# A change to a kernel

A Trainium2 kernel in raw Bass. Each change is traced through the code before it is run; then its result is given, and at the end why.

## The inputs

From the reference program:

~~~python
kernel_name = 'mk_decoder_postln_d1_seqx_r8_08af9e'
~~~

The reference program's inputs, by name, type and shape:

~~~text
x: float32 [2, 256, 512]
ctx_4096: float32 [2, 512, 512]
L0_attn_A_log: float32 [512, 16]
L0_attn_D: float32 [512]
L0_attn_x_proj_w: float32 [48, 512]
L0_attn_dt_proj_w: float32 [512, 16]
L0_attn_dt_proj_b: float32 [512]
L0_xattn_Wq: float32 [512, 4096]
L0_xattn_Wk: float32 [512, 1024]
L0_xattn_Wv: float32 [512, 1024]
L0_xattn_Wo: float32 [4096, 512]
L0_xattn_q_norm_w: float32 [128]
L0_xattn_k_norm_w: float32 [128]
L0_ffn_W_gate: float32 [512, 8]
L0_ffn_b_gate: float32 [8]
L0_ffn_W_e: float32 [8, 512, 512]
L0_ffn_b_e: float32 [8, 512]
~~~

## The kernel

This version passes the check below. Parts that the changes do not touch are left out, as marked.

~~~python
import concourse.bass as bass
from concourse import mybir
from contextlib import ExitStack
fp32 = mybir.dt.float32
fp16 = mybir.dt.float16
u32 = mybir.dt.uint32
ALU = mybir.AluOpType
ACT = mybir.ActivationFunctionType
AX = mybir.AxisListType
P = 128
NB, SX, SC, DM = 2, 256, 512, 512
NT = NB * SX
TT = NT // P
CT = NB * SC // P
HC = DM // P
NS, DTR = 16, 16
NCH = 4
NPC = NS // NCH
KVH, HD, GRP = 8, 128, 4
KX = SX
KL = SC + SX
KT = KL // P
# ... lines 23 to 29 stand in the diff
PIECES = 8 + CT + 8
PC_K, PC_V = 0, 12
PC_C = (8, 16)
SLOT_LD = 4
def decoder_layer(nc, xT, pieces, wx, wdt, dtb, alog, dskip, qnw, knw, wa, wb,
                  wg, bg, be, scratch, out):
    ctx = ExitStack()
    with ctx:
        def sb(name, shape, dt=fp32):
            return ctx.enter_context(nc.sbuf_tensor(name, shape, dt))
        def sem(name):
            return ctx.enter_context(nc.semaphore(name))
        class Arena:
            def __init__(self, name, kbytes):
                self.t, self.at, self.size = sb(name, [P, kbytes * 256]), 0, kbytes * 256
# ... lines 45 to 51 left out
        kTc = [sb(f"kTc_{s}", [P, KVH, NB * SC], fp16) for s in ("hi", "lo")]
        Vc = [sb(f"Vc_{s}", [P, CT, KVH * HD], fp16) for s in ("hi", "lo")]
# ... lines 54 to 72 left out
        ssq = sb("ssq", [P, GRP, TT])
        cq = sb("cq", [P, GRP, TT])
# ... lines 75 to 77 left out
        RA = Arena("RA", 48)
        pc = [RA.view(PIECES * 256, fp16).rearrange("p (k n) -> p k n", k=PIECES) for _ in range(2)]
        RA.again()
        q = [RA.view(GRP * NT // 2, fp16).rearrange("p (h n) -> p h n", h=GRP) for _ in range(2)]
        sqq = RA.view(NT)
        pt = [[RA.view(KL // 2, fp16).rearrange("p (k n) -> p k n", k=KT) for _ in range(2)] for _ in range(2)]
        oT = [RA.view(GRP * NT // 2, fp16).rearrange("p (h n) -> p h n", h=GRP) for _ in range(2)]
        be_s = RA.view(NE * DM).rearrange("p (e n) -> p e n", e=NE)
        zb = [RA.view(DM) for _ in range(2)]
        rb = [RA.view(DM) for _ in range(2)]
        RB = Arena("RB", 84)
        Bb = RB.view(NS * SX).rearrange("p (n t) -> p n t", n=NS)
        Cb = RB.view(NS * SX).rearrange("p (n t) -> p n t", n=NS)
        xT_s = RB.view(HC * NT).rearrange("p (c t) -> p c t", c=HC)
        dA = [RB.view(NPC * SX) for _ in range(2)]
        W = [RB.view(NPC * SX) for _ in range(NCH)]
        stg = [RB.view(DM) for _ in range(SLOT_LD)]
        dt_s = RB.view(NB * HC * SX).rearrange("p (j t) -> p j t", j=NB * HC)
        kn = [RB.view(DM) for _ in range(2)]
        u_s = Vc[1][:, CT - 1, 0:512].bitcast(fp32)
        wdt_s, xp_s, wx_s = kn[0], kn[1], u_s[:, 0:HC * 48].rearrange("p (c r) -> p c r", c=HC)
        dA_all = RB.t[:, 2 * NS * SX + HC * NT:2 * NS * SX + HC * NT + 2 * NPC * SX]
        x1_all = x1[:, :, :].rearrange("p t n -> p (t n)")
# ... lines 101 to 106 stand in the diff
        Vx = [RB.view(TT * 512, fp16).rearrange("p (k n) -> p k n", k=TT) for _ in range(2)]
        xh = [RB.view(HC * NT // 2, fp16).rearrange("p (c t) -> p c t", c=HC) for _ in range(2)]
        wA = [RB.view(HC * DM // 2, fp16).rearrange("p (c n) -> p c n", c=HC) for _ in range(2)]
        wA_f = RB.view(HC * DM).rearrange("p (c n) -> p c n", c=HC)
        wB = [RB.view(HC * DM // 2, fp16).rearrange("p (c n) -> p c n", c=HC) for _ in range(2)]
        wB_f = RB.view(HC * DM).rearrange("p (c n) -> p c n", c=HC)
        Pb_at = RB.at
        Pb = [RB.view(KL) for _ in range(4)]
        RB.at = Pb_at
        x2T = RB.view(HC * NT).rearrange("p (c t) -> p c t", c=HC)
        lgt, top, wsel, wtmp = (RB.view(TT * NE).rearrange("p (t e) -> p t e", t=TT) for _ in range(4))
        tix = RB.view(TT * NE, u32).rearrange("p (t e) -> p t e", t=TT)
        tixf = RB.view(TT * 2).rearrange("p (t e) -> p t e", t=TT)
        def pb(name, banks):
            return ctx.enter_context(nc.psum_tensor(name, [P, banks * 512], fp32))
        PS = [pb("PS0", 2), pb("PS1", 2)]
        PTT, PO, PG = pb("PTT", 2), pb("PO", 1), pb("PG", 1)
        kvp = [PS[0][:, 0:512], PS[0][:, 512:1024], PO[:, :], PG[:, :]]
        ktp = [PS[1][:, 0:512], PS[1][:, 512:1024]]
        yp = PTT[:, :].rearrange("p (t n) -> p t n", t=2)[:, :, 0:P]
# ... lines 127 to 138 stand in the diff
            "a_ld", "a_hi", "a_split", "b_ld", "b_hi", "b_split",
            "s_mm", "mx_done", "negb_done", "exp_done", "rl_done", "norm_done", "t_done", "pt_hi", "pt_lo", "pv_done",
            "o_hi", "o_lo", "wo_mm", "wo_add", "q_mm", "q_hi", "q_sq", "q_lo", "ss_mm", "ss_read", "cq_done",
            "lg_mm", "lg_b", "lg_top", "lg_ix", "lg_f", "lg_eq", "lg_w", "f_mm", "z_done", "relu_done", "acc_done",
            "o_dma", "pool_waited")}
        x_ld = [sem(f"x_ld{c}") for c in range(HC)]
        pc_ld = [sem(f"pc_ld{k}") for k in range(SLOT_LD)]
        bc_ld = [sem(f"bc_ld{c}") for c in range(NCH)]
        N_SMALL = 8
        block = ctx.enter_context(nc.Block())
        def bc_chunk(b, c):
            for dst, row in ((Bb, 0), (Cb, NS)):
                src = scratch[row + c * NPC:row + (c + 1) * NPC, b * SX:(b + 1) * SX]
                nc.sync.dma_start(dst[:, c * NPC:(c + 1) * NPC, :], src.partition_broadcast(P)).then_inc(bc_ld[c], 16)
        @block.sync
        def _(sp):
            for c in range(HC):
                sp.dma_start(xT_s[:, c, :], xT[c * P:(c + 1) * P, :]).then_inc(x_ld[c], 16)
            def piece(i, k):
                sp.dma_start(stg[k], pieces[i * SLOT_LD + k, :, :]).then_inc(pc_ld[k], 16)
            for k in range(SLOT_LD):
                piece(0, k)
            def refill(i):
                for k in range(SLOT_LD):
                    sp.wait_ge(S["split_v"] if k < 2 else S["split_p"], 2 * i - 1 + k % 2)
# ... lines 164 to 174 left out
            with sp.Fori(4, PIECES // SLOT_LD) as i:
# ... lines 176 to 179 left out
            sp.wait_ge(S["r_ev"], NB * HC + 1)
            sp.dma_start(wA_f, wa[0]).then_inc(S["a_ld"], 16)
            sp.dma_start(wB_f, wb[0]).then_inc(S["b_ld"], 16)
            sp.wait_ge(S["kv_mm"], 4 * (CT + TT))
            sp.dma_start(be_s, be.partition_broadcast(P)).then_inc(S["ld_be"], 16)
            with sp.Fori(1, KVH + NE // 2) as i:
# ... lines 186 to 194 left out
        def _(pool):
            pool.memset(ident[:, :], 0.0).then_inc(S["const_ready"], 1)
            pool.wait_ge(S["const_ready"], 1)
            pool.affine_select(out=ident[:, :], in_=ident[:, :], compare_op=ALU.not_equal, fill=1.0, base=0,
                               pattern=[[-1, P]], channel_multiplier=1).then_inc(S["const_ready"], 1)
            pool.memset(ones[:, :], 1.0).then_inc(S["const_ready"], 1)
            pool.memset(half[:, :], -0.5).then_inc(S["const_ready"], 1)
            for e in range(NE):
                pool.memset(iot[:, e:e + 1], float(e)).then_inc(S["const_ready"], 1)
            def waited():
                pool.sem_inc(S["pool_waited"], 1)
            def hi_lo(src, hi, lo, s_hi, n, s_lo):
                pool.tensor_scalar(hi, src, 1.0, 1.0, ALU.mult, ALU.mult).then_inc(s_hi, 1)
                pool.wait_ge(s_hi, n + 1)
                pool.tensor_tensor(lo, src, hi, ALU.subtract).then_inc(s_lo, 1)
# ... lines 210 to 215 stand in the diff
                pool.wait_ge(S["k_sq"], 2 * j + 2)
                waited()
                pool.tensor_scalar(rk[:, :], ssk[:, :], 1.0 / HD, RMS_EPS, ALU.mult, ALU.add).then_inc(S["rk_tmp"], 1)
                pool.wait_ge(S["rk_tmp"], j + 1)
                pool.tensor_tensor(rk[:, :], rk[:, :], half[:, :], ALU.pow).then_inc(S["k_r"], 1)
            def scan_step(b, i, first=False):
                j = i + HC * b
                pool.tensor_tensor(u_s, dt_s[:, j, :], xT_s[:, i, b * SX:(b + 1) * SX], ALU.mult)\
                    .then_inc(S["u_ready"], 1)
                for c in range(NCH):
                    pool.wait_ge(bc_ld[c], 32 * (b + 1))
                    if c == 0:
                        pool.wait_ge(S["u_ready"], j + 1)
                    if c % 2:
                        pool.wait_ge(S["y_mm"], 2 * j + c // 2 + 1)
                    elif not first:
                        pool.wait_ge(S["pair_added_v"] if c else S["pair_added_p"], j)
                    ub = u_s.unsqueeze(1).broadcast_to([P, NPC, SX])
                    pool.tensor_tensor(W[c].rearrange("p (n t) -> p n t", n=NPC), Bb[:, c * NPC:(c + 1) * NPC, :],
                                       ub, ALU.mult).then_inc(S["dBx_ready"], 1)
# ... lines 236 to 242 left out
            def w_piece(s, i, c, free=None):
# ... lines 244 to 249 left out
                pool.tensor_scalar(w[0][:, c, :], f[:, c, :], 1.0, 1.0, ALU.mult, ALU.mult).then_inc(S[h], 1)
                pool.wait_ge(S[h], 4 * i + c + 1)
                last = pool.tensor_tensor(w[1][:, c, :], f[:, c, :], w[0][:, c, :], ALU.subtract)
                if c == HC - 1:
                    last.then_inc(S[sp_], 1)
            def ln_rstd(m):
                h = 2 * (m % 2)
                pool.wait_ge(S["ln_mv"], 2 * (m + 1))
                pool.tensor_scalar(rstd[:, h:h + 2], mv[:, h:h + 2, 1], LN_EPS, 1.0, ALU.add, ALU.mult)\
# ... lines 259 to 264 left out
            scan_step(0, 0, first=True)
            with pool.Fori(1, HC) as i:
                scan_step(0, i)
            pool.wait_ge(S["dt_ready"], 2)
            with pool.Fori(0, HC) as i:
                scan_step(1, i)
            ln_rstd(0)
            ln_rstd(1)
            rk_of(CT)
            pool.wait_ge(S["y_mm"], 2 * NB * HC + 2)
            for c in range(HC):
                w_piece(0, 0, c)
            with pool.Fori(CT + 1, CT + TT) as j:
                rk_of(j)
            def cq_of(n):
# ... lines 280 to 286 stand in the diff
                if not (first and s == 0):
                    pool.wait_ge(S["rl_done"], n)
                    k = (s - 1) % SLOTS
                    waited()
                    pool.tensor_scalar(Pb[(s - 1) % 4], Pb[(s - 1) % 4], rl[:, k:k + 1], 1.0, ALU.mult, ALU.mult)\
# ... lines 292 to 298 stand in the diff
                if s in B_AT:
                    w_piece(1, g, B_AT.index(s), (S["wo_mm"], 4 * g) if s == B_AT[0] and not first else None)
            def body(g, first=False, final=False):
                for s in range(SLOTS):
                    slot(g, s, first)
                    if not final and s in SS_AT[:2]:
                        cq_of((g + 1, SS_AT.index(s)))
            body(0, first=True)
            with pool.Fori(1, KVH - 1) as g:
                body(g)
            body(KVH - 1, final=True)
            slot(KVH, 0, last=True)
            ln_rstd(2)
            ln_rstd(3)
            pool.wait_ge(S["wo_mm"], 4 * KVH)
            for c in range(HC):
                w_piece(1, KVH, c)
            with pool.Fori(1, NE // 2) as k:
# ... lines 317 to 322 left out
        @block.scalar
        def _(act):
            act.dma_start(wx_s, wx.rearrange("(c p) r -> p c r", p=P)).then_inc(S["ld_wx"], 16)
            small = [(wdt_s[0:DTR, :], wdt), (dtb_s[:, :], dtb),
                     (A_s[:, :], alog), (dsk_s[:, :], dskip), (qkw[:, :], qnw), (knw_s[:, :], knw),
                     (wg_s[:, :, :], wg.rearrange("(c p) e -> p c e", p=P)), (bg_s[:, :], bg.partition_broadcast(P))]
            assert len(small) == N_SMALL
            for dst, src in small:
                act.dma_start(dst, src).then_inc(S["ld_small"], 16)
            act.wait_ge(S["xp_mm"], 1)
            act.activation(xp_s[0:48, :], PS[1][0:48, 512:1024], ACT.Copy).then_inc(S["xp_sb"], 1)
            act.wait_ge(S["ld_small"], 16 * N_SMALL)
            act.activation(A_s[:, :], A_s[:, :], ACT.Exp).then_inc(S["A_exp"], 1)
            for b in range(NB):
                act.wait_ge(S["dtl_mm"], HC * (b + 1))
# ... lines 338 to 354 stand in the diff
                i = j[1]
                j = j[0]
                act.wait_ge(S["h_ready"], NCH * j + c + 1)
                for n in range(NPC):
                    last = act.activation(dA[c % 2][:, n * SX + 1:(n + 1) * SX], dt_s[:, j, 1:SX],
                                          ACT.Exp, scale=A_s[:, bass.ds(i * NS + c * NPC + n, 1)])
                last.then_inc(S["dA_ready"], 1)
            def k_square(j, blk):
                act.wait_ge(S["kv_mm"], 4 * j + blk + 1)
                act.wait_ge(S["k_tr"], 2 * j + blk + 1)
                for h in range(4):
                    last = act.activation(kn[blk][:, h * HD:(h + 1) * HD], kvp[blk][:, h * HD:(h + 1) * HD], ACT.Square,
                                          accum_out=ssk[:, 4 * blk + h:4 * blk + h + 1])
                last.then_inc(S["k_sq"], 1)
            def k_high(j, blk, dst):
                act.wait_ge(S["k_tr"], 2 * j + blk + 3)
                act.activation(dst, ktp[blk].rearrange("p (h t) -> p h t", h=4), ACT.Copy, scale=qkw[:, 0:1])\
                    .then_inc(S["k_hi"], 1)
            def v_high(j, blk, dst):
                act.wait_ge(S["kv_mm"], 4 * j + 2 + blk + 1)
                act.activation(dst, kvp[2 + blk], ACT.Copy).then_inc(S["v_hi"], 1)
            act.wait_ge(S["qkw_ready"], 2)
            act.wait_ge(S["dt_ready"], 1)
# ... lines 378 to 383 stand in the diff
                    k_high(j, k, kTc[0][:, 4 * k:4 * k + 4, bass.ts(j, P)])
            def scan_step(b, i, former):
                j = i + HC * b
# ... lines 387 to 392 stand in the diff
                act.activation(xd[:, :], xT_s[:, i, b * SX:(b + 1) * SX], ACT.Copy, scale=dsk_s[:, bass.ds(i, 1)])\
                    .then_inc(S["xd_ready"], 1)
# ... lines 395 to 401 stand in the diff
            with act.Fori(1, HC) as i:
                scan_step(0, i, (0, i - 1))
            act.wait_ge(S["dt_ready"], 2)
            scan_step(1, 0, (0, HC - 1))
            with act.Fori(1, HC) as i:
                scan_step(1, i, (1, i - 1))
            y_evac(1, HC - 1)
            ctx_k_high(1, HC - 1)
            def xT_high(m, wide):
                for c in range(2):
                    bank = xtb[m % 2][c].rearrange("p (c t) -> p c t", c=2)
                    part = (slice(None), slice(2 * c, 2 * c + 2), slice(m % 2 * SX, (m % 2 + 1) * SX))
                    act.wait_ge(S["xT_tr"], 2 * m + c + 1)
                    if wide:
                        act.activation(x2T[part], bank, ACT.Copy).then_inc(S["xT_f"], 1)
                    act.activation(xh[0][part], bank, ACT.Copy).then_inc(S["xT_hi"], 1)
            def kv_high(t):
                j = t + CT
# ... lines 420 to 427 left out
            with act.Fori(1, TT) as t:
                kv_high(t)
            def q_evac(g, h, bank=PG, first=False):
                n = 4 * g + h
                act.wait_ge(S["q_mm"], n + 1)
                act.activation(q[0][:, h, :], bank[:, :], ACT.Copy).then_inc(S["q_hi"], 1)
# ... lines 434 to 436 left out
            def slot(g, s, first=False, final=False):
                n = SLOTS * g + s
                if not (first and s < 2):
                    act.wait_ge(S["t_done"], n - 1)
                    if not (first and s < 4):
                        act.wait_ge(S["pv_done"], n - 3)
                    act.activation(pt[s % 2][0], PTT[:, 0:KL].rearrange("p (k n) -> p k n", k=KT), ACT.Copy)\
                        .then_inc(S["pt_hi"], 1)
                act.wait_ge(S["negb_done"], n + 1)
                if not (first and s < 4):
                    act.wait_ge(S["t_done"], n - 3)
                h, t = s // 4, s % 4
                act.activation(Pb[s % 4], PS[s % 2][:, 0:KL], ACT.Exp, scale=cq[:, h, t:t + 1],
                               bias=negb[:, s:s + 1], accum_out=lsum[:, s:s + 1]).then_inc(S["exp_done"], 1)
                if s % 4 == 2 and not (first and s == 2):
                    h = (s // 4 - 1) % 4
                    act.wait_ge(S["pv_done"], n - 2)
# ... lines 454 to 465 stand in the diff
            with act.Fori(1, KVH - 1) as g:
                for s in range(SLOTS):
                    slot(g, s)
            for s in range(SLOTS):
                slot(KVH - 1, s, final=True)
            for s in range(3):
                n = SLOTS * KVH + s
                if s < 2:
                    act.wait_ge(S["t_done"], n - 1)
                    act.wait_ge(S["pv_done"], n - 3)
                    act.activation(pt[s % 2][0], PTT[:, 0:KL].rearrange("p (k n) -> p k n", k=KT), ACT.Copy)\
                        .then_inc(S["pt_hi"], 1)
                else:
                    act.wait_ge(S["pv_done"], n - 2)
                    act.activation(oT[0][:, 3, :], PO[:, :], ACT.Copy).then_inc(S["o_hi"], 1)
            xT_high(2, True)
            xT_high(3, True)
            def relu(ep, u, t, first=False):
                J = 8 * ep + 4 * u + t
                act.wait_ge(S["z_done"], J + 1)
                if not (first and u == 0 and t < 2):
                    act.wait_ge(S["acc_done"], J - 1)
                act.activation(rb[t % 2], zb[t % 2], ACT.Relu, scale=wsel[:, t, bass.ds(2 * ep + u, 1)])\
                    .then_inc(S["relu_done"], 1)
            act.wait_ge(S["lg_w"], 1)
            for u in range(2):
                for t in range(TT):
                    relu(0, u, t, first=True)
            with act.Fori(1, NE // 2) as ep:
                for u in range(2):
                    for t in range(TT):
                        relu(ep, u, t)
        @block.vector
# ... lines 499 to 506 stand in the diff
            dve.tensor_tensor(qkw[:, :], qkw[:, :], knw_s[:, :], ALU.mult).then_inc(S["qkw_ready"], 1)
            dve.tensor_scalar(dsk_s[:, :], dsk_s[:, :], 1.0, None, ALU.add).then_inc(S["qkw_ready"], 1)
            def splits(i):
                split(i, 0)
                split(i, 1)
            splits(0)
            splits(1)
            dve.wait_ge(S["A_exp"], 1)
            dve.tensor_scalar(A_s[:, :], A_s[:, :], -1.0, None, ALU.mult).then_inc(S["A_ready"], 1)
            def sp_error(b):
                dve.wait_ge(S["sp_exp"], b + 1)
                dve.tensor_scalar(sp_u[b], sp_e[b], 1.0, None, ALU.add).then_inc(S["sp_v"], 1)
                dve.wait_ge(S["sp_v"], b + 1)
                dve.scalar_tensor_tensor(sp_u[b], sp_u[b], -1.0, sp_e[b], ALU.add, ALU.subtract).then_inc(S["sp_diff"], 1)
            def sp_positive(b):
                for c in range(HC):
# ... lines 523 to 532 stand in the diff
                dve.wait_ge(S["sp_max"], HC * (b + 1))
# ... lines 534 to 548 stand in the diff
                dve.tensor_tensor(kn[blk].rearrange("p (h d) -> p h d", h=4), kvp[blk].rearrange("p (h d) -> p h d", h=4),
                                  rk[:, 4 * blk:4 * blk + 4].unsqueeze(2).broadcast_to([P, 4, HD]), ALU.mult).then_inc(S["k_n"], 1)
            def k_low(j, blk, hi, lo):
                dve.wait_ge(S["k_hi"], 2 * j + blk + 1)
                dve.scalar_tensor_tensor(lo, ktp[blk].rearrange("p (h t) -> p h t", h=4), qkw[:, 0:1], hi,
                                         ALU.mult, ALU.subtract).then_inc(S["k_lo"], 1)
            def v_low(j, blk, hi, lo):
                dve.wait_ge(S["v_hi"], 2 * j + blk + 1)
                dve.tensor_tensor(lo, kvp[2 + blk], hi, ALU.subtract).then_inc(S["v_lo"], 1)
            def ctx_k_low(b, i, blk):
                j = i + HC * b
                k_low(j, blk, *[kTc[w][:, 4 * blk:4 * blk + 4, bass.ts(j, P)] for w in range(2)])
            def scan_step(b, i, former):
                j = i + HC * b
                vd = [[Vc[w][:, j, 512 * k:512 * k + 512] for w in range(2)] for k in range(2)]
                def scan(c):
                    dve.wait_ge(S["dA_ready"], NCH * j + c + 1)
                    dve.wait_ge(S["dBx_ready"], NCH * j + c + 1)
                    dve.tensor_tensor_scan(W[c], dA[c % 2], W[c], 0.0, ALU.mult, ALU.add).then_inc(S["h_ready"], 1)
                    dve.wait_ge(S["h_ready"], NCH * j + c + 3)
                    dve.tensor_tensor(W[c], W[c], Cb[:, c * NPC:(c + 1) * NPC, :].rearrange("p n t -> p (n t)"),
                                      ALU.mult).then_inc(S["g_ready"], 1)
                scan(0)
                if not former:
                    sp_positive(1)
                scan(1)
                if former:
                    ctx_k_low(*former, 0)
# ... lines 577 to 579 left out
                if former:
                    ctx_k_low(*former, 1)
                else:
                    splits(4)
# ... lines 584 to 586 left out
                if not former:
                    splits(5)
# ... lines 589 to 593 left out
            with dve.Fori(1, HC) as i:
# ... lines 595 to 601 left out
            def apply_norm(m):
                dve.wait_ge(S["ln_mv"], 2 * m + 2)
                dve.wait_ge(S["ln_rstd"], m + 1)
                for t in range(m % 2 * 2, m % 2 * 2 + 2):
                    dve.tensor_scalar(x1[:, t, :], x1[:, t, :], mv[:, t, 0:1], rstd[:, t:t + 1],
                                      ALU.subtract, ALU.mult).then_inc(S["ln_x"], 1)
            def xT_low(m):
                for c in range(2):
# ... lines 610 to 612 left out
                    dve.tensor_tensor(xh[1][part], bank, xh[0][part], ALU.subtract).then_inc(S["xT_lo"], 1)
            def kv_low(t):
                j = t + CT
# ... lines 616 to 623 left out
            with dve.Fori(1, HC) as i:
# ... lines 625 to 629 left out
            dve.wait_ge(S["r_ev"], NB * HC + 1)
# ... lines 631 to 634 left out
            with dve.Fori(1, TT) as t:
                kv_low(t)
            def q_low(g, h, bank=PG):
                dve.wait_ge(S["q_hi"], 4 * g + h + 1)
                dve.wait_ge(S["q_sq"], 4 * g + h + 1)
                dve.tensor_tensor(q[1][:, h, :], bank[:, :], q[0][:, h, :], ALU.subtract).then_inc(S["q_lo"], 1)
            def ss_evac(g, h, bank=PG):
                dve.wait_ge(S["ss_mm"], 4 * g + h + 1)
                dve.tensor_scalar(ssq[:, h, :], bank[:, 0:TT], HD * RMS_EPS, None, ALU.add).then_inc(S["ss_read"], 1)
            def pt_low(n, s):
                dve.wait_ge(S["pt_hi"], n - 1)
                dve.tensor_tensor(pt[s % 2][1], PTT[:, 0:KL].rearrange("p (k n) -> p k n", k=KT), pt[s % 2][0],
                                  ALU.subtract).then_inc(S["pt_lo"], 1)
            def o_low(n, h):
                dve.wait_ge(S["o_hi"], n)
                dve.tensor_tensor(oT[1][:, h, :], PO[:, :], oT[0][:, h, :], ALU.subtract).then_inc(S["o_lo"], 1)
            def wo_add(g, t, bank=PG):
                dve.wait_ge(S["wo_mm"], 4 * g + t + 1)
                dve.tensor_tensor(x1[:, t, :], x1[:, t, :], bank[:, :], ALU.add).then_inc(S["wo_add"], 1)
            def recip(n, s):
                dve.wait_ge(S["exp_done"], n)
                k = (s - 1) % SLOTS
                dve.reciprocal(rl[:, k:k + 1], lsum[:, k:k + 1]).then_inc(S["rl_done"], 1)
            def slot(g, s, first=False, final=False):
                n = SLOTS * g + s
                if not (first and s == 0):
                    recip(n, s)
                dve.wait_ge(S["s_mm"], n + 1)
                dve.reduce_max(mx[:, s:s + 1], PS[s % 2][:, 0:KL], AX.X).then_inc(S["mx_done"], 1)
                if s % 4 == 0:
                    dve.wait_ge(S["cq_done"], 4 * g + s // 4 + 1)
                dve.wait_ge(S["mx_done"], n + 1)
                dve.scalar_tensor_tensor(negb[:, s:s + 1], mx[:, s:s + 1], -1.0, cq[:, s // 4, s % 4:s % 4 + 1],
# ... lines 668 to 688 stand in the diff
            for s in range(SLOTS):
                slot(0, s, first=True)
            with dve.Fori(1, KVH - 1) as g:
                for s in range(SLOTS):
                    slot(g, s)
            for s in range(SLOTS):
                slot(KVH - 1, s, final=True)
            recip(SLOTS * KVH, 0)
            for s in range(2):
                pt_low(SLOTS * KVH + s, s)
            o_low(4 * KVH, 3)
            for b in range(NB):
                for t in range(2 * b, 2 * b + 2):
                    wo_add(KVH - 1, t, fbank[t])
                if b == 0:
                    dve.wait_ge(S["wo_add"], 4 * KVH - 2)
                    stats(2)
            apply_norm(2)
            dve.wait_ge(S["wo_add"], 4 * KVH)
# ... lines 708 to 712 left out
            for t in range(TT):
                dve.wait_ge(S["lg_mm"], TT)
                dve.tensor_tensor(lgt[:, t, :], PO[:, t * NE:(t + 1) * NE], bg_s[:, :], ALU.add)\
# ... lines 716 to 725 left out
            for t in range(TT):
                dve.tensor_scalar(wsel[:, t, :], iot[:, :], tixf[:, t, 0:1], 0.5, ALU.is_equal, ALU.mult)\
                    .then_inc(S["lg_eq"], 1)
                dve.tensor_scalar(wtmp[:, t, :], iot[:, :], tixf[:, t, 1:2], 0.5, ALU.is_equal, ALU.mult)\
# ... lines 730 to 749 left out
            def experts(ep, final=False):
                for u in range(2):
                    for t in range(TT):
# ... lines 753 to 756 left out
                        if final and u == 1 and t == 2:
                            dve.wait_ge(S["acc_done"], J)
                            stats(4)
            with dve.Fori(1, NE // 2 - 1) as ep:
                experts(ep)
            experts(NE // 2 - 1, final=True)
# ... lines 763 to 768 left out
        def _(pe):
# ... lines 770 to 776 left out
            for b in range(NB):
# ... lines 778 to 782 left out
            def kv_block(j, blk, src, w0):
                if blk < 2:
                    pe.wait_ge(S["k_n"], 2 * j + blk + 1)
                else:
                    pe.wait_ge(S["v_lo"], 2 * j + blk - 1)
                m = 0
                for a, w in PASS:
                    for c in range(HC):
                        last = pe.matmul(kvp[blk], src(a, c), pc[w][:, w0 + c, :], start=(m == 0), stop=(m == 11))
                        m += 1
                last.then_inc(S["kv_mm"], 1)
            def k_transpose(j, blk):
                pe.wait_ge(S["k_n"], 2 * j + blk + 3)
                pe.wait_ge(S["k_lo"], 2 * j + blk + 1)
                for h in range(4):
                    last = pe.transpose(ktp[blk][:, h * P:(h + 1) * P], kn[blk][:, h * P:(h + 1) * P], ident[:, :])
                last.then_inc(S["k_tr"], 1)
# ... lines 800 to 813 left out
            pe.sem_inc(S["v_lo"], 2)
# ... lines 815 to 819 left out
            for b in range(NB):
                with pe.Fori(0, HC) as i:
                    j = i + HC * b
                    def src(a, c):
                        return pc[a][:, PC_C[b] + j, c * P:(c + 1) * P]
                    def splits(groups):
                        pe.wait_ge(S["split_v"], 2 * groups)
                        pe.wait_ge(S["split_p"], 2 * groups)
                    splits((3, 6)[b])
                    kv_block(j, 0, src, PC_K)
                    kv_block(j, 1, src, PC_K + 4)
                    splits((4, 6)[b])
                    kv_block(j, 2, src, PC_V)
                    splits((5, 6)[b])
                    pe.wait_ge(S["sp_max"], 2 * HC)
                    kv_block(j, 3, src, PC_V + 4)
                    y_sum(b, i, 0)
                    y_sum(b, i, 1)
                    k_transpose(j, 0)
                    k_transpose(j, 1)
            def xT_transpose(m):
                pe.wait_ge(S["ln_x"], 2 * m + 2)
                for c in range(HC):
                    for t in range(2):
                        last = pe.transpose(xtb[m % 2][c // 2][:, c % 2 * SX + t * P:c % 2 * SX + (t + 1) * P],
# ... lines 845 to 851 stand in the diff
                kv_block(j, 0, src, PC_K)
# ... lines 853 to 869 stand in the diff
                m = 0
                for w, a in PASS:
                    for c in range(HC):
                        last = pe.matmul(bank[:, :], wA[w][:, c, h * HD:(h + 1) * HD], xh[a][:, c, :],
                                         start=(m == 0), stop=(m == 11))
                        m += 1
                last.then_inc(S["q_mm"], 1)
            def ss_job(g, h, bank=PG):
                pe.wait_ge(S["q_sq"], 4 * g + h + 1)
                pe.wait_ge(S["q_lo"], 4 * g + h + 1)
                for t in range(TT):
                    last = pe.matmul(bank[:, t:t + 1], sqq[:, t * P:(t + 1) * P], ones[:, :], start=True, stop=True)
                last.then_inc(S["ss_mm"], 1)
            def wo_job(g, t, bank=PG, heads=range(GRP)):
                for h in heads:
# ... lines 885 to 887 left out
                    if t == 0 and h == GRP - 1:
                        pe.wait_ge(S["o_lo"], 4 * g + 4)
                    for a, w in PASS:
                        last = pe.matmul(bank[:, :], oT[a][:, h, t * P:(t + 1) * P], wB[w][:, h, :],
                                         start=(h == 0 and (a, w) == PASS[0]),
                                         stop=(h == GRP - 1 and (a, w) == PASS[-1]))
                if GRP - 1 in heads:
                    last.then_inc(S["wo_mm"], 1)
            def scores(g, s, n, first):
# ... lines 897 to 900 left out
                if t == 0:
                    pe.wait_ge(S["q_lo"], 4 * g + h + 1)
# ... lines 903 to 909 left out
            def probs_T(s, n, first):
# ... lines 911 to 913 left out
                for k in range(KT):
                    last = pe.transpose(PTT[:, k * P:(k + 1) * P], Pb[(s - 2) % 4][:, k * P:(k + 1) * P], ident[:, :])
                last.then_inc(S["t_done"], 1)
            def values(g, s, n, first):
# ... lines 918 to 920 left out
                pe.wait_ge(S["pt_lo"], n - 2)
                if t == 0 and not (first and s == 3):
                    pe.wait_ge(S["o_lo"], 4 * g + k4 // 4)
                m = 0
                for w, a in PASS:
                    for k in range(KT):
                        v = Vc[w][:, b * 4 + k, bass.ts(g, HD)] if k < 4 else Vx[w][:, b * 2 + k - 4, bass.ts(g, HD)]
                        last = pe.matmul(PO[:, t * P:(t + 1) * P], v, pt[(s - 3) % 2][a][:, k, :],
                                         start=(m == 0), stop=(m == 3 * KT - 1))
                        m += 1
                last.then_inc(S["pv_done"], 1)
            def slot(g, s, first=False, final=False):
                n = SLOTS * g + s
                scores(g, s, n, first)
                if not (first and s < 2):
# ... lines 936 to 973 stand in the diff
                for s in range(SLOTS):
                    slot(g, s)
            for s in range(SLOTS):
                slot(KVH - 1, s, final=True)
            for s in range(3):
                n = SLOTS * KVH + s
                if s < 2:
                    probs_T(s, n, False)
                values(KVH - 1, s, n, False)
                if s < 2:
                    pe.wait_ge(S["exp_done"], n - 1)
                    for t in (2 * s, 2 * s + 1):
                        wo_job(KVH - 1, t, fbank[t], range(GRP - 1))
            for t in range(TT):
                wo_job(KVH - 1, t, fbank[t], (GRP - 1,))
            xT_transpose(2)
            def logits():
                pe.wait_ge(S["xT_f"], 4)
                pe.wait_ge(S["xT_lo"], 6)
                for t in range(TT):
                    for c in range(HC):
                        last = pe.matmul(PO[:, t * NE:(t + 1) * NE], x2T[:, c, t * P:(t + 1) * P], wg_s[:, c, :],
                                         start=(c == 0), stop=(c == HC - 1))
                    last.then_inc(S["lg_mm"], 1)
            def expert(ep, u, first=False):
                pe.wait_ge(S[("a_split", "b_split")[u]], KVH + 1 + ep)
                w = (wA, wB)[u]
                for t in range(TT):
                    if first and u == 0:
                        pe.wait_ge(S["wo_add"], 4 * KVH)
# ... lines 1004 to 1019 left out
            with pe.Fori(1, NE // 2) as ep:
# ... lines 1021 to 1024 left out
def kernel(x, ctx_4096, L0_attn_A_log, L0_attn_D, L0_attn_x_proj_w, L0_attn_dt_proj_w, L0_attn_dt_proj_b,
# ... lines 1026 to 1036 left out
    ctx_t = a(ctx_4096).reshape(CT, P, HC, P).transpose(0, 3, 2, 1)
    ctx_t = ctx_t.reshape(CT, P, DM)
    pieces = np.concatenate([wk.transpose(0, 2, 1, 3).reshape(8, P, DM), ctx_t[:CT // 2],
                             wv.transpose(0, 2, 1, 3).reshape(8, P, DM), ctx_t[CT // 2:]])
    wq = chunked(L0_xattn_Wq, GRP * HD)
    wo = a(L0_xattn_Wo).reshape(KVH, GRP, HD, DM).transpose(0, 2, 1, 3)
# ... lines 1043 to 1066 left out
    return np.asarray(r.results[0]["out"]).reshape(NB, SX, DM)
~~~

## The check

Each version is built for the chip and then run in the instruction-level simulator with its race detector on. The run must end, and the outputs must be finite and agree with the reference within bounds. A version can fail by a data race, a semaphore race, a deadlock, NaN or inf, wrong values, a read of memory that it has not written, or a refusal by the build. The simulator fills memory that was never written with NaN and refuses most reads of bytes that still belong to an earlier tile.

## Change 1, to the kernel above

~~~diff
--- before.py
+++ after.py
@@ -23,7 +23,7 @@
 SLOTS = GRP * TT
 WO_AT = (3, 4, 5, 6)
 Q_AT = (11, 13, 15, 1)
-SS_AT = (12, 14, 0, 2)
+SS_AT = (12, 14, 0, 7)
 A_AT, B_AT = (3, 4, 6, 8), (10, 11, 13, 15)
 NE = 8
 RMS_EPS, LN_EPS = 1e-6, 1e-5
@@ -101,6 +101,7 @@
         HW = HC * SX
         sp_e = [dA_all[:, 0:HW], x1_all[:, 0:HW]]
         sp_l = [dA_all[:, HW:2 * HW], x1_all[:, HW:2 * HW]]
+        sp_r = [Vc[1][:, 2 + 2 * b:4 + 2 * b, :].rearrange("p k n -> p (k n)").bitcast(fp32) for b in range(NB)]
         sp_u = [Vc[0][:, 4 + 2 * b:6 + 2 * b, :].rearrange("p k n -> p (k n)").bitcast(fp32) for b in range(NB)]
         RB.again()
         kTx = [RB.view(KVH * NT // 2, fp16).rearrange("p (h n) -> p h n", h=KVH) for _ in range(2)]
@@ -127,12 +128,12 @@
         dtp = [[PTT[:, c * SX:(c + 1) * SX] for c in range(HC)],
                [PS[1][:, 512:768], PS[1][:, 768:1024], PG[:, 0:SX], PG[:, SX:2 * SX]]]
         xtb = [[PO[:, :], PG[:, :]], [PTT[:, 0:512], PTT[:, 512:1024]]]
-        q0b = [PO[:, :], PTT[:, 0:512], PTT[:, 512:1024], PG[:, :]]
+        q0b = [PTT[:, 0:512], PTT[:, 512:1024], PO[:, :]]
         fbank = [PS[0][:, 0:512], PS[0][:, 512:1024], PS[1][:, 0:512], PS[1][:, 512:1024]]
         S = {n: sem(n) for n in (
             "ld_wx", "ld_small", "ld_be", "const_ready", "xp_mm", "xp_sb", "bc_out", "dtl_mm", "sp_abs",
             "sp_exp", "sp_ln", "sp_diff", "sp_max", "sp_inv", "sp_v", "A_exp", "A_ready", "qkw_ready", "split_v", "split_p", "dt_ready",
-            "split_hi_v", "split_hi_p",
+            "split_hi_v", "split_hi_a", "split_hi_p",
             "zero_ready", "xd_ready", "u_ready", "dA_ready", "dBx_ready", "h_ready", "g_ready", "pair_added_v", "pair_added_p", "y_mm",
             "r_ev", "kv_mm", "k_sq", "rk_tmp", "k_r", "k_n", "k_tr", "k_hi", "k_lo", "v_hi", "v_lo",
             "ln_st", "ln_mv", "ln_eps", "ln_rstd", "ln_x", "xT_tr", "xT_hi", "xT_lo", "xT_f",
@@ -210,6 +211,11 @@
             def split(i):
                 for k in (2, 3):
                     pool.wait_ge(pc_ld[k], 16 * i + 16)
+                    if i >= 3:
+                        pool.wait_ge(S["split_hi_a"], SLOT_LD * (i - 3) + k + 1)
+                        pool.tensor_tensor(pc[1][:, i * SLOT_LD + k, :], stg[k], pc[0][:, i * SLOT_LD + k, :],
+                                           ALU.subtract).then_inc(S["split_p"], 1)
+                        continue
                     hi_lo(stg[k], pc[0][:, i * SLOT_LD + k, :], pc[1][:, i * SLOT_LD + k, :],
                           S["split_hi_p"], 2 * i + k - 2, S["split_p"])
             def rk_of(j):
@@ -280,7 +286,7 @@
                 h = n[1]
                 pool.wait_ge(S["ss_read"], 4 * n[0] + h + 1)
                 pool.tensor_tensor(cq[:, h, :], ssq[:, h, :], half[:, 0:TT], ALU.pow).then_inc(S["cq_done"], 1)
-            for h in range(GRP - 1):
+            for h in range(2):
                 cq_of((0, h))
             def slot(g, s, first=False, last=False):
                 n = SLOTS * g + s
@@ -292,7 +298,7 @@
                         .then_inc(S["norm_done"], 1)
                 if last:
                     return
-                if s in SS_AT[2:] and not (first and s == SS_AT[2]):
+                if s in SS_AT[2:]:
                     cq_of((g, SS_AT.index(s)))
                 if s in A_AT:
                     w_piece(0, g + 1, A_AT.index(s), (S["q_mm"], 4 * g + 4) if s == A_AT[0] else None)
@@ -338,17 +344,13 @@
                 for c in range(HC):
                     act.activation(dt_s[:, HC * b + c, :], dtp[b][c], ACT.Abs, bias=dtb_s[:, c:c + 1])\
                         .then_inc(S["sp_abs"], 1)
-            for b in range(NB):
                 act.wait_ge(S["sp_abs"], HC * (b + 1))
                 act.activation(sp_e[b], flat(dt_s[:, HC * b:HC * b + HC, :]), ACT.Exp, scale=-1.0)\
                     .then_inc(S["sp_exp"], 1)
-            for b in range(NB):
                 act.wait_ge(S["sp_exp"], b + 1)
                 act.activation(sp_l[b], sp_e[b], ACT.Ln, bias=1.0).then_inc(S["sp_ln"], 1)
-            for b in range(NB):
                 act.wait_ge(S["sp_ln"], b + 1)
-                act.wait_ge(S["sp_diff"], b + 1)
-                act.activation(sp_e[b], sp_l[b], ACT.Exp, scale=-1.0).then_inc(S["sp_inv"], 1)
+                act.activation(sp_r[b], sp_l[b], ACT.Exp, scale=-1.0).then_inc(S["sp_inv"], 1)
             act.wait_ge(S["A_ready"], 1)
             act.wait_ge(S["zero_ready"], 2)
             def exps(j, c):
@@ -378,6 +380,10 @@
             def y_evac(b, i):
                 act.wait_ge(S["y_mm"], 2 * (i + HC * b) + 4)
                 act.activation(x1[:, 2 * b:2 * b + 2, bass.ts(i, P)], yp, ACT.Copy).then_inc(S["r_ev"], 1)
+            def split_high(i):
+                for k in range(SLOT_LD):
+                    act.wait_ge(pc_ld[k], 16 * i + 16)
+                    act.activation(pc[0][:, i * SLOT_LD + k, :], stg[k], ACT.Copy).then_inc(S["split_hi_a"], 1)
             def ctx_k_high(b, i):
                 j = i + HC * b
                 for k in range(2):
@@ -387,6 +393,8 @@
                 vd = [Vc[0][:, j, 512 * k:512 * k + 512] for k in range(2)]
                 exps((j, i), 0)
                 exps((j, i), 1)
+                if not former:
+                    split_high(3)
                 if former:
                     y_evac(*former)
                     ctx_k_high(*former)
@@ -395,7 +403,11 @@
                 k_square(j, 0)
                 exps((j, i), 2)
                 k_square(j, 1)
+                if not former:
+                    split_high(4)
                 exps((j, i), 3)
+                if not former:
+                    split_high(5)
                 v_high(j, 0, vd[0])
                 v_high(j, 1, vd[1])
             scan_step(0, 0, None)
@@ -454,12 +466,12 @@
                     if s > 2 and not first:
                         act.wait_ge(S["wo_mm"], 4 * g)
                     act.activation(oT[0][:, h, :], PO[:, :], ACT.Copy).then_inc(S["o_hi"], 1)
-                if s == Q_AT[3] and not first:
+                if s == Q_AT[3]:
                     q_evac(g, 3)
                 if s in Q_AT[:3] and not final:
                     q_evac(g + 1, Q_AT.index(s))
             act.wait_ge(S["kv_mm"], 4 * (CT + TT))
-            for h in range(GRP):
+            for h in range(GRP - 1):
                 q_evac(0, h, q0b[h], first=True)
             for s in range(SLOTS):
                 slot(0, s, first=True)
@@ -499,8 +511,11 @@
         def _(dve):
             def split(i, k):
                 dve.wait_ge(pc_ld[k], 16 * i + 16)
-                dve.tensor_copy(pc[0][:, i * SLOT_LD + k, :], stg[k]).then_inc(S["split_hi_v"], 1)
-                dve.wait_ge(S["split_hi_v"], 2 * i + k + 1)
+                if i < 3:
+                    dve.tensor_copy(pc[0][:, i * SLOT_LD + k, :], stg[k]).then_inc(S["split_hi_v"], 1)
+                    dve.wait_ge(S["split_hi_v"], 2 * i + k + 1)
+                else:
+                    dve.wait_ge(S["split_hi_a"], SLOT_LD * (i - 3) + k + 1)
                 dve.tensor_tensor(pc[1][:, i * SLOT_LD + k, :], stg[k], pc[0][:, i * SLOT_LD + k, :], ALU.subtract)\
                     .then_inc(S["split_v"], 1)
             dve.wait_ge(S["ld_small"], 16 * N_SMALL)
@@ -523,10 +538,10 @@
                     dve.tensor_scalar(dt_s[:, HC * b + c, :], dtp[b][c], dtb_s[:, c:c + 1], 0.0, ALU.add, ALU.max)\
                         .then_inc(S["sp_max"], 1)
             def sp_sum(b):
-                e, l, u = sp_e[b], sp_l[b], sp_u[b]
+                r, l, u = sp_r[b], sp_l[b], sp_u[b]
                 d = flat(dt_s[:, HC * b:HC * b + HC, :])
                 dve.wait_ge(S["sp_inv"], b + 1)
-                dve.tensor_tensor(u, u, e, ALU.mult).then_inc(S["sp_v"], 1)
+                dve.tensor_tensor(u, u, r, ALU.mult).then_inc(S["sp_v"], 1)
                 dve.wait_ge(S["sp_v"], NB + 2 * b + 1)
                 dve.tensor_tensor(l, l, u, ALU.subtract).then_inc(S["sp_v"], 1)
                 dve.wait_ge(S["sp_v"], NB + 2 * b + 2)
@@ -534,15 +549,15 @@
                 dve.tensor_tensor(d, d, l, ALU.add).then_inc(S["dt_ready"], 1)
             sp_error(0)
             dve.wait_ge(S["sp_exp"], 1)
-            splits(2)
             sp_positive(0)
-            sp_error(1)
             sp_sum(0)
             dve.wait_ge(S["dt_ready"], 1)
             for k in range(2):
                 z = dA[k].rearrange("p (n t) -> p n t", n=NPC)[:, :, 0:1]
                 dve.memset(z, 0.0).then_inc(S["zero_ready"], 1)
             dve.sem_inc(S["h_ready"], 2)
+            splits(2)
+            sp_error(1)
             splits(3)
             def k_norm(j, blk):
                 dve.wait_ge(S["k_r"], j + 1)
@@ -668,21 +683,20 @@
                                          ALU.mult, ALU.mult).then_inc(S["negb_done"], 1)
                 if not (first and s < 2):
                     pt_low(n, s)
+                if s in SS_AT[2:]:
+                    ss_evac(g, SS_AT.index(s))
+                if s in SS_AT[:2] and not final:
+                    ss_evac(g + 1, SS_AT.index(s))
                 if s % 4 == 2 and not (first and s == 2):
                     o_low(4 * g + s // 4, (s // 4 - 1) % 4)
-                if s in SS_AT[2:] and not (first and s == SS_AT[2]):
-                    ss_evac(g, SS_AT.index(s), q0b[3] if first else PG)
                 if s in WO_AT and not first:
                     wo_add(g - 1, WO_AT.index(s))
-                if s == Q_AT[3] and not first:
+                if s == Q_AT[3]:
                     q_low(g, 3)
-                if not final:
-                    if s in Q_AT[:3]:
-                        q_low(g + 1, Q_AT.index(s))
-                    if s in SS_AT[:2]:
-                        ss_evac(g + 1, SS_AT.index(s))
+                if s in Q_AT[:3] and not final:
+                    q_low(g + 1, Q_AT.index(s))
             dve.wait_ge(S["kv_mm"], 4 * (CT + TT))
-            for h in range(GRP):
+            for h in range(GRP - 1):
                 q_low(0, h, q0b[h])
                 if h:
                     ss_evac(0, h - 1, q0b[h - 1])
@@ -845,7 +859,7 @@
                                             x1[:, m % 2 * 2 + t, c * P:(c + 1) * P], ident[:, :])
                     if c % 2:
                         last.then_inc(S["xT_tr"], 1)
-            def kv_tile(t):
+            def kv_products(t):
                 def src(a, c):
                     return xh[a][:, c, bass.ts(t, P)]
                 j = t + CT
@@ -853,17 +867,20 @@
                 kv_block(j, 1, src, PC_K + 4)
                 kv_block(j, 2, src, PC_V)
                 kv_block(j, 3, src, PC_V + 4)
-                k_transpose(j, 0)
-                k_transpose(j, 1)
+            def kv_transposes(t):
+                k_transpose(t + CT, 0)
+                k_transpose(t + CT, 1)
             pe.wait_ge(S["v_lo"], 2 * CT + 2)
             xT_transpose(0)
             pe.wait_ge(S["xT_lo"], 2)
-            kv_tile(0)
+            kv_products(0)
             pe.wait_ge(S["r_ev"], NB * HC + 1)
             xT_transpose(1)
+            kv_transposes(0)
             pe.wait_ge(S["xT_lo"], 4)
-            with pe.Fori(1, TT) as t:
-                kv_tile(t)
+            with pe.Fori(1, TT - 1) as t:
+                kv_products(t)
+                kv_transposes(t)
             def q_job(g, h, bank=PG):
                 if h == 0:
                     pe.wait_ge(S["a_split"], g + 1)
@@ -936,38 +953,38 @@
                     probs_T(s, n, first)
                 if s % 4 != 3 and not (first and s < 3):
                     values(g if s >= 3 else g - 1, s, n, first)
-                if s in SS_AT[2:] and not (first and s == SS_AT[2]):
+                if s in SS_AT[2:]:
+                    if s == SS_AT[3] and not first:
+                        pe.wait_ge(S["wo_add"], 4 * g)
                     ss_job(g, SS_AT.index(s))
                 if s in WO_AT and not first:
                     t = WO_AT.index(s)
                     if t == 0:
-                        pe.wait_ge(S["ss_read"], 4 * g + 4)
+                        pe.wait_ge(S["q_lo"], 4 * g + 4)
                     else:
                         pe.wait_ge(S["wo_add"], 4 * g - 4 + t)
                     wo_job(g - 1, t)
-                if s == Q_AT[3] and not first:
+                if s == Q_AT[3]:
                     pe.wait_ge(S["ss_read"], 4 * g + 3)
                     q_job(g, 3)
                 if not final:
                     if s in Q_AT[:3]:
                         h = Q_AT.index(s)
-                        if h:
-                            pe.wait_ge(S["ss_read"], 4 * g + 4 + h)
-                        elif first:
-                            pe.wait_ge(S["ss_read"], 4)
-                        else:
-                            pe.wait_ge(S["wo_add"], 4 * g)
+                        pe.wait_ge(S["ss_read"], 4 * g + 4 + h)
                         q_job(g + 1, h)
                     if s in SS_AT[:2]:
                         ss_job(g + 1, SS_AT.index(s))
                 if s % 4 == 3:
                     values(g, s, n, first)
+            kv_products(TT - 1)
+            q_job(0, 0, q0b[0])
+            kv_transposes(TT - 1)
+            q_job(0, 1, q0b[1])
+            ss_job(0, 0, q0b[0])
+            pe.wait_ge(S["v_lo"], 2 * (CT + TT) + 2)
+            q_job(0, 2, q0b[2])
+            ss_job(0, 1, q0b[1])
             pe.wait_ge(S["k_lo"], 2 * (CT + TT) + 2)
-            pe.wait_ge(S["v_lo"], 2 * (CT + TT) + 2)
-            for h in range(GRP):
-                q_job(0, h, q0b[h])
-                if h:
-                    ss_job(0, h - 1, q0b[h - 1])
             for s in range(SLOTS):
                 slot(0, s, first=True)
             with pe.Fori(1, KVH - 1) as g:
~~~

### Trace

1. Diff, in order.
- `SS_AT` last entry 2 becomes 7.
- New `sp_r[b]`: `Vc[1]` tiles 2-3 (b=0) and 4-5 (b=1), as fp32.
- `q0b` shrinks to three banks: PTT low, PTT high, PO.
- New semaphore `split_hi_a`.
- Pool `split`: for `i >= 3` waits on `split_hi_a` and only writes the low half.
- Pool: `cq_of((0, h))` for two heads, not three; the `first` exception at `SS_AT[2]` goes.
- ACT softplus: three loops over b merged into one, the wait on `sp_diff` dropped, inverse written to `sp_r[b]`.
- ACT: `split_high(3..5)` added to the first scan step; q head 3 evacuated in slot 1 of the first group too.
- DVE `split`: high half by DVE only for `i < 3`.
- DVE `sp_sum` reads `sp_r`; order is now `sp_error(0)`, `sp_positive(0)`, `sp_sum(0)`, zeroing, `splits(2)`, `sp_error(1)`, `splits(3)`.
- DVE and PE slots reordered; `kv_tile` split into products and transposes; the last tile interleaved with the first q jobs.

2. Size and legality of `sp_r`. `HW = HC * SX` is 4*256 = 1024 fp32. Two `Vc` tiles hold 2*1024 fp16, which bitcast to 1024 fp32. The shapes match `sp_l[b]` and `sp_u[b]`. `sp_u` lies in `Vc[0]` tiles 4-5 and 6-7, a different tensor, and `u_s` is in `Vc[1]` tile 7. There is no overlap. ACT writes SBUF, DVE reads SBUF: legal.

3. Does dropping `sp_diff` leave ACT overwriting something DVE still reads? The old inverse wrote `sp_e[b]`, which `sp_error(b)` reads, so it needed `sp_diff`. The new one writes `sp_r[b]`, read only in `sp_sum(b)` after `dve.wait_ge(S["sp_inv"], b + 1)`. The dropped wait had no other printed use on ACT. `sp_e[0]` and `sp_l[0]` are the dA area; ACT's `exps` overwrites it only after `h_ready`, which `dve.sem_inc(S["h_ready"], 2)` raises after `sp_sum(0)`. That closes the hazard on b=0.

4. ACT merged loop, b=0: four Abs, wait `sp_abs >= 4`, Exp gives `sp_exp` 1, Ln gives `sp_ln` 1, inverse gives `sp_inv` 1. b=1: wait `sp_abs >= 8`, then 2, 2, 2. Each read follows a wait on the matching count. Nothing here waits on DVE, so `sp_inv` reaches 1 independently.

5. DVE reorder, counts of `sp_v`. Three kinds of line touch it in print:
- `sp_error(b)`: `dve.tensor_scalar(sp_u[b], sp_e[b], 1.0, None, ALU.add).then_inc(S["sp_v"], 1)`, then `dve.wait_ge(S["sp_v"], b + 1)`. The second operation increments `sp_diff`, not `sp_v`.
- `sp_sum(b)`: the product increments `sp_v`, then `dve.wait_ge(S["sp_v"], NB + 2 * b + 1)`.
- `sp_sum(b)`: the subtraction increments `sp_v`, then `dve.wait_ge(S["sp_v"], NB + 2 * b + 2)`.
The `NB` term supposes that both `sp_error` calls have incremented before `sp_sum(0)`. In the old order: error 0 gives 1, error 1 gives 2, product gives 3 (wait 3), subtraction gives 4 (wait 4), and `sp_sum(1)` gives 5 and 6. These counts agree exactly.

6. The new order by hand:
- `sp_error(0)`: `sp_v` = 1, wait for 1 passes, `sp_diff` = 1.
- Wait `sp_exp >= 1` passes.
- `sp_positive(0)`: its operations increment `sp_max`, four times; `sp_v` stays 1.
- `sp_sum(0)`: wait `sp_inv >= 1` passes by step 4. The product increments: `sp_v` = 2. Next, `dve.wait_ge(S["sp_v"], NB + 2 * b + 1)` asks for 2 + 0 + 1 = 3.
Who supplies the third? The next `sp_v` increments are the subtraction behind this very wait and `sp_error(1)`, placed after `splits(2)` on the same DVE queue. DVE cannot pass the wait to reach either.

7. Could another engine raise `sp_v`? No printed line on Pool, ACT, PE or sync increments it. Some lines are left out, but a hidden extra increment would have made the old waits of 3 and 4 satisfiable before their producers finished, and the old totals fit with no surplus. The printed lines therefore leave `sp_v` at 2 for good.

8. What stops with it: `dt_ready` never reaches 1, so ACT blocks at `act.wait_ge(S["dt_ready"], 1)`. `zero_ready` is not raised, so ACT stops even earlier at `act.wait_ge(S["zero_ready"], 2)`. `h_ready` gets no priming 2. Without dA there are no scans, and no output.

9. Chunk splitting, had DVE gone on. ACT `split_high(3)` gives `split_hi_a` 1 to 4, `split_high(4)` 5 to 8, `split_high(5)` 9 to 12. DVE waits 4*(i-3)+k+1: for i=3, 1 and 2; Pool waits 3 and 4; for i=5, 9 to 12. `splits(3)` stands behind the h_ready priming, and of `h_ready` ACT needs only 1 and 2 before `split_high(3)`. No cycle there. Sync's refill needs `split_v` or `split_p`, whose increments follow the high half by a wait, so `stg` is not overwritten early.

10. Is any race met before the hang? Step 3's accesses are ordered up to this point, and `sp_e[1]`, `sp_l[1]` are in x1, whose first other printed writer, `y_evac`, comes after scan work that never starts. The merged ACT loop writes x1 and `Vc[1]` at a time with no printed reader of them.

11. The attention side. In the first group, slot 0 does ss job 2 from PG, slot 1 does `q_job(0, 3)` after `ss_read` 3, and slot 7 does ss job 3. In later groups PG passes from q head 3 in slot 1 to output products in slots 3-6 behind `q_lo >= 4g+4`, then to slot 7 behind `wo_add >= 4g`. `cq_done` for head 3 arrives from slot 7, needed in slot 12. For head 2 the first group's q reads `q0b[2]` = PO, and the ss result goes to PG. No count here disagrees, and execution does not arrive at it.

12. Weighing. The single finding is the wait in `sp_sum(0)`: it asks for 3 with only two increments ahead of it, the third lying behind it on the same queue. It is independent of timing and so certain on every schedule. The forecast is a deadlock, early in the softplus phase, before any output is written.

Verdict before the run: it deadlocks (chance of passing: 2 in 100).

### Result

The version failed with a data race.

~~~text
RaceCondition: Single-core race (core 0)
READ(Vc_hi) without proper synchronization with prior op WRITE(Vc_hi) which is DVE instruction #13, but this READ is only synchronized with DVE instructions through #12.
Prior Instruction I-2113 : DVE TensorScalarPtr wait:S[sp_v]>=1 out=[dt.float32@Vc_hi_set+2048:[[4096, 128], [1, 1024]]] in=[dt.float32@Vc_hi_set+2048:[[4096, 128], [1, 1024]], -1, dt.float32@RB_set+10240:[[21504, 128], [1, 1024]]] op0=AluOpType.add reverse0=False op1=AluOpType.subtract reverse1=False apply_transpose=False is_tensor_scalar_addr=False is_scalar_tensor_tensor=True is_tensor_tensor_scan=False negate_second_output=False  update:S[sp_diff]++1
Current Instruction I-2120 : DVE TensorTensor wait:S[sp_inv]>=1 out=[dt.float32@Vc_hi_set+2048:[[4096, 128], [1, 1024]]] in=[dt.float32@Vc_hi_set+2048:[[4096, 128], [1, 1024]], dt.float32@Vc_lo_set+1024:[[4096, 128], [1, 1024]]] op=AluOpType.mult  update:S[sp_v]++1
~~~

## Trying a fix

The message names two DVE instructions. I-2113, DVE #13, writes `sp_u[0]` (`Vc_hi` at 2048) and raises `sp_diff`. I-2120, the product in `sp_sum(0)`, reads it after waiting only for `sp_inv`, so it is ordered through #12. Before the change, ACT waited for `sp_diff` before the inverse, and `sp_inv` carried that order; removing `act.wait_ge(S["sp_diff"], b + 1)` broke it. The repair needs that wait in `sp_sum`, on DVE, because ACT's new `sp_r` output does not need it. Steps 5 and 6 rightly found a second fault: the moved `sp_error(1)` leaves `sp_v` at 2 against a wait for 3. In the new order each half adds three, so its waits must be `3 * b + 1`, `3 * b + 2` and `3 * b + 3`.

~~~diff
--- before.py
+++ after.py
@@ -532,5 +532,5 @@
                 dve.wait_ge(S["sp_exp"], b + 1)
                 dve.tensor_scalar(sp_u[b], sp_e[b], 1.0, None, ALU.add).then_inc(S["sp_v"], 1)
-                dve.wait_ge(S["sp_v"], b + 1)
+                dve.wait_ge(S["sp_v"], 3 * b + 1)
                 dve.scalar_tensor_tensor(sp_u[b], sp_u[b], -1.0, sp_e[b], ALU.add, ALU.subtract).then_inc(S["sp_diff"], 1)
             def sp_positive(b):
@@ -542,8 +542,9 @@
                 d = flat(dt_s[:, HC * b:HC * b + HC, :])
                 dve.wait_ge(S["sp_inv"], b + 1)
+                dve.wait_ge(S["sp_diff"], b + 1)
                 dve.tensor_tensor(u, u, r, ALU.mult).then_inc(S["sp_v"], 1)
-                dve.wait_ge(S["sp_v"], NB + 2 * b + 1)
+                dve.wait_ge(S["sp_v"], 3 * b + 2)
                 dve.tensor_tensor(l, l, u, ALU.subtract).then_inc(S["sp_v"], 1)
-                dve.wait_ge(S["sp_v"], NB + 2 * b + 2)
+                dve.wait_ge(S["sp_v"], 3 * b + 3)
                 dve.wait_ge(S["sp_max"], HC * (b + 1))
                 dve.tensor_tensor(d, d, l, ALU.add).then_inc(S["dt_ready"], 1)
~~~

The product now follows the completed difference for each half. The `sp_v` waits become 1, 2, 3 for b=0 and 4, 5, 6 for b=1, each just behind its own increment, so neither a deadlock nor an early pass remains there. The call of `sp_sum(1)` is not printed but likely follows `sp_error(1)`. The main risk is a fault hidden so far in the new splitting order or the rearranged attention slots, which the first run never reached. Chance of passing: 77 in 100.

The patched version passed the check.

The run confirms that the `sp_diff` wait and the new `sp_v` counts together pass; the patched version was not run on a chip. The patch cures the fault for the check and keeps the change's new order. No run tested the counts alone. The try says that the repair needs the `sp_diff` wait in `sp_sum`, which is too strict: by the printed code the same wait put back on ACT, before the inverse, would cover the read too (not run), though it would hold ACT for an order that its own output does not need. The forecast guessed at the unprinted call of `sp_sum(1)`.

## Why change 1 failed

Off TensorE, program order on one engine does not complete a read-after-write for the race detector: a wait or an explicit drain has to cover the write. The Trainium skill states on its Vector engine page that the DRAIN does not make such a pair safe; it is the race message that asks for the synchronization here. Before the change, the cover was transitive, through ACT's wait and then `sp_inv`.

A wait for a count also has to be reachable from increments that do not stand behind it on the same queue. That rule decides the second fault, which no run showed, since the first run stopped at the race.

On the chip (not run), this pair is likely harmless. The same page says that the DRAIN does not make such a pair safe, but that one intervening DVE operation removed the staleness measured. The `tensor_scalar` operations of `sp_positive(0)` intervene.

On a chip. Only the checker objects to this; by the code and the pages no harm to the result on a chip follows (not run).

The trace in hindsight. Step 3 went wrong. It quoted the dropped `sp_diff` wait but asked only whether ACT might overwrite `sp_e[b]`, then held that the wait "had no other printed use on ACT". Asking which wait covers the read of `sp_u[0]` in `dve.tensor_tensor(u, u, r, ALU.mult)` would have shown that nothing does.

Step 10 then declared no race before the hang without visiting this read. It also spoke of "no printed reader" of x1 and `Vc[1]`, though ACT itself reads `sp_e[1]` and `sp_l[1]` in x1, and the product in `sp_sum(0)` reads `sp_r[0]` in `Vc[1]`, behind `sp_inv`.

Steps 5 to 7 found a second fault in the counts, but the product issues before the wait that would hang, so the race is met first and step 12's forecast of a deadlock, with the counts as "the single finding", was wrong. They left out its mirror image: with `sp_v` at 3 after `sp_sum(0)`, the old wait for 2 in `sp_error(1)` would pass early. The patched version waits for 4 there.

Step 1 miscounted: the diff removes three `for b in range(NB):` headers, so four loops became one, not three.

To carry over. When a change deletes a wait on another engine, list every later read or write that relied on it transitively, including the first engine's accesses to its own earlier writes. Check those accesses before ranking a hang that lies behind them.
